# Vector engine's last-batch tail: expert combine, shared-expert add and layer-norm statistics reordered

A Trainium2 kernel in raw Bass, reviewed for correctness before it was run.

## The reference

~~~python
import numpy as np
import jax
import jax.numpy as jnp
def _softmax(x, axis=-1):
    return jax.nn.softmax(x, axis=axis)
def _gelu(x):
    return jax.nn.gelu(x, approximate=True)
def _silu(x):
    return jax.nn.silu(x)
def _sigmoid(x):
    return jax.nn.sigmoid(x)
def _layernorm(x, axis=-1, eps=1e-05):
    m = jnp.mean(x, axis=axis, keepdims=True)
    v = jnp.var(x, axis=axis, keepdims=True)
    return (x - m) / jnp.sqrt(v + eps)
def _scatter_add(tgt, idx, src, axis=0):
    return tgt.at[idx].add(src)
def _segment_sum(src, seg, n):
    return jax.ops.segment_sum(src, seg, n)
kernel_name = 'mk_seq_postln_d1_jaxref_r4_4b3da6'
def setup_inputs(seed: int=0):
    np.random.seed(seed)
    _w = jnp.asarray
    def _L0_attn_setup():
        import jax, jax.numpy as jnp
        import numpy as np
        EMBED = 256
        HEADS = 16
        HDIM = EMBED // HEADS
        B, S = (4, 1024)
        key = jax.random.key(seed)
        ks = jax.random.split(key, 11)
        scale = 1.0 / np.sqrt(EMBED)
        def lin(k):
            return jax.random.uniform(k, (EMBED, EMBED), jnp.float32, -scale, scale)
        def bias(k):
            return jax.random.uniform(k, (EMBED,), jnp.float32, -scale, scale)
        return {'x': jax.random.normal(ks[0], (B, S, EMBED), jnp.float32), 'Wq': lin(ks[1]), 'bq': bias(ks[2]), 'Wk': lin(ks[3]), 'bk': bias(ks[4]), 'Wv': lin(ks[5]), 'bv': bias(ks[6]), 'Wg': lin(ks[7]), 'bg': bias(ks[8]), 'Wo': lin(ks[9]), 'bo': bias(ks[10])}
    _L0_attn_in = _L0_attn_setup()
    def _L0_ffn_setup():
        import jax, jax.numpy as jnp
        import numpy as np
        from jax import lax
        DIM = 256
        N_EXPERTS = 16
        TOPK = 4
        N_GROUPS = 4
        TOPK_GROUPS = 2
        ROUTE_SCALE = 1.0
        INTER = 128
        SHARED_INTER = 2 * INTER
        def _gate(x, gate_w):
            T = x.shape[0]
            logits = x @ gate_w.T
            scores = jax.nn.softmax(logits.astype(jnp.float32), axis=-1)
            original_scores = scores
            g = scores.reshape(T, N_GROUPS, N_EXPERTS // N_GROUPS)
            group_scores = g.max(axis=-1)
            _, gidx = lax.top_k(group_scores, TOPK_GROUPS)
            gmask = jnp.zeros_like(group_scores).at[jnp.arange(T)[:, None], gidx].set(1.0)
            masked = (g * gmask[..., None]).reshape(T, N_EXPERTS)
            _, indices = lax.top_k(masked, TOPK)
            weights = jnp.take_along_axis(original_scores, indices, axis=1)
            weights = weights * ROUTE_SCALE
            return (weights.astype(x.dtype), indices)
        key = jax.random.key(seed)
        ks = jax.random.split(key, 8)
        s = lambda fan_in: 1.0 / np.sqrt(fan_in)
        return {'x': jax.random.normal(ks[0], (2, 256, DIM), dtype=jnp.float32), 'gate_w': jax.random.normal(ks[1], (N_EXPERTS, DIM), dtype=jnp.float32) * s(DIM), 'w1': jax.random.normal(ks[2], (N_EXPERTS, DIM, INTER), dtype=jnp.float32) * s(DIM), 'w2': jax.random.normal(ks[3], (N_EXPERTS, INTER, DIM), dtype=jnp.float32) * s(INTER), 'w3': jax.random.normal(ks[4], (N_EXPERTS, DIM, INTER), dtype=jnp.float32) * s(DIM), 'ws1': jax.random.normal(ks[5], (DIM, SHARED_INTER), dtype=jnp.float32) * s(DIM), 'ws2': jax.random.normal(ks[6], (SHARED_INTER, DIM), dtype=jnp.float32) * s(SHARED_INTER), 'ws3': jax.random.normal(ks[7], (DIM, SHARED_INTER), dtype=jnp.float32) * s(DIM)}
    _L0_ffn_in = _L0_ffn_setup()
    _d = {'L0_attn_x': _L0_attn_in['x'], 'L0_attn_Wq': _L0_attn_in['Wq'], 'L0_attn_bq': _L0_attn_in['bq'], 'L0_attn_Wk': _L0_attn_in['Wk'], 'L0_attn_bk': _L0_attn_in['bk'], 'L0_attn_Wv': _L0_attn_in['Wv'], 'L0_attn_bv': _L0_attn_in['bv'], 'L0_attn_Wg': _L0_attn_in['Wg'], 'L0_attn_bg': _L0_attn_in['bg'], 'L0_attn_Wo': _L0_attn_in['Wo'], 'L0_attn_bo': _L0_attn_in['bo'], 'L0_ffn_gate_w': _L0_ffn_in['gate_w'], 'L0_ffn_w1': _L0_ffn_in['w1'], 'L0_ffn_w2': _L0_ffn_in['w2'], 'L0_ffn_w3': _L0_ffn_in['w3'], 'L0_ffn_ws1': _L0_ffn_in['ws1'], 'L0_ffn_ws2': _L0_ffn_in['ws2'], 'L0_ffn_ws3': _L0_ffn_in['ws3']}
    _x0 = _d['L0_attn_x']
    _d['L0_attn_x'] = jax.random.normal(jax.random.fold_in(jax.random.key(seed), 1), (8, 512, 256), dtype=_x0.dtype)
    del _x0
    return _d
def reference(L0_attn_x, L0_attn_Wq, L0_attn_bq, L0_attn_Wk, L0_attn_bk, L0_attn_Wv, L0_attn_bv, L0_attn_Wg, L0_attn_bg, L0_attn_Wo, L0_attn_bo, L0_ffn_gate_w, L0_ffn_w1, L0_ffn_w2, L0_ffn_w3, L0_ffn_ws1, L0_ffn_ws2, L0_ffn_ws3):
    def _L0_attn_ref(x, Wq, bq, Wk, bk, Wv, bv, Wg, bg, Wo, bo):
        import jax, jax.numpy as jnp
        import numpy as np
        EMBED = 256
        HEADS = 16
        HDIM = EMBED // HEADS
        B, S = (4, 1024)
        b, s, _ = x.shape
        def split_heads(t):
            return t.reshape(b, s, HEADS, HDIM).transpose(0, 2, 1, 3)
        q = split_heads(x @ Wq + bq)
        k = split_heads(x @ Wk + bk)
        v = split_heads(x @ Wv + bv)
        q = jax.nn.elu(q) + 1.0
        k = jax.nn.elu(k) + 1.0
        kv = jnp.einsum('bhsd,bhse->bhde', k, v)
        attn = jnp.einsum('bhsd,bhde->bhse', q, kv)
        attn = attn.transpose(0, 2, 1, 3).reshape(b, s, EMBED)
        gate = jax.nn.sigmoid(x @ Wg + bg)
        out = gate * attn @ Wo + bo
        return out
    def _L0_ffn_ref(x, gate_w, w1, w2, w3, ws1, ws2, ws3):
        import jax, jax.numpy as jnp
        import numpy as np
        from jax import lax
        DIM = 256
        N_EXPERTS = 16
        TOPK = 4
        N_GROUPS = 4
        TOPK_GROUPS = 2
        ROUTE_SCALE = 1.0
        INTER = 128
        SHARED_INTER = 2 * INTER
        def _gate(x, gate_w):
            T = x.shape[0]
            logits = x @ gate_w.T
            scores = jax.nn.softmax(logits.astype(jnp.float32), axis=-1)
            original_scores = scores
            g = scores.reshape(T, N_GROUPS, N_EXPERTS // N_GROUPS)
            group_scores = g.max(axis=-1)
            _, gidx = lax.top_k(group_scores, TOPK_GROUPS)
            gmask = jnp.zeros_like(group_scores).at[jnp.arange(T)[:, None], gidx].set(1.0)
            masked = (g * gmask[..., None]).reshape(T, N_EXPERTS)
            _, indices = lax.top_k(masked, TOPK)
            weights = jnp.take_along_axis(original_scores, indices, axis=1)
            weights = weights * ROUTE_SCALE
            return (weights.astype(x.dtype), indices)
        shape = x.shape
        xt = x.reshape(-1, DIM)
        T = xt.shape[0]
        weights, indices = _gate(xt, gate_w)
        c = jnp.zeros((T, N_EXPERTS), dtype=xt.dtype)
        c = c.at[jnp.arange(T)[:, None], indices].add(weights)
        h1 = jnp.einsum('td,edi->tei', xt, w1)
        h3 = jnp.einsum('td,edi->tei', xt, w3)
        a = jax.nn.silu(h1) * h3
        y = jnp.einsum('tei,eid,te->td', a, w2, c)
        z = jax.nn.silu(xt @ ws1) * (xt @ ws3) @ ws2
        return (y + z).reshape(shape)
    x = L0_attn_x
    x = _layernorm(x + _L0_attn_ref(x, L0_attn_Wq, L0_attn_bq, L0_attn_Wk, L0_attn_bk, L0_attn_Wv, L0_attn_bv, L0_attn_Wg, L0_attn_bg, L0_attn_Wo, L0_attn_bo), axis=-1)
    x = _layernorm(x + _L0_ffn_ref(x, L0_ffn_gate_w, L0_ffn_w1, L0_ffn_w2, L0_ffn_w3, L0_ffn_ws1, L0_ffn_ws2, L0_ffn_ws3), axis=-1)
    return x
_drawn_inputs = setup_inputs
def setup_inputs(seed=0):
    import zlib
    import numpy as np
    out = dict(_drawn_inputs(seed))
    spreads = {}
    factors = {'L0_attn_bq': 5.237, 'L0_attn_bk': 6.473, 'L0_attn_bo': 64.0}
    for name, (base, spread) in spreads.items():
        noise = np.random.default_rng([zlib.crc32(name.encode()), seed]).standard_normal(out[name].shape)
        drawn = base * np.exp(spread * noise) if base else spread * noise
        out[name] = jnp.asarray(drawn.astype(out[name].dtype))
    for name, factor in factors.items():
        out[name] = (out[name] * factor).astype(out[name].dtype)
    return out
~~~

## The kernel before

This version passed the check below.

Parts that the change does not touch are left out, as marked.

~~~python
from contextlib import ExitStack
import concourse.bass as bass
from concourse import mybir
F32 = mybir.dt.float32
HI = mybir.dt.float16
LO = mybir.dt.bfloat16
U32 = mybir.dt.uint32
I32 = mybir.dt.int32
ALU = mybir.AluOpType
ACT = mybir.ActivationFunctionType
AX_X = mybir.AxisListType.X
P = 128
LN_EPS = 1e-5
HDIM = 16
GROUPS = 4
TOP_GROUPS = 2
TOP_K = 4
TAKEN = -1.0
FILLER = -2.0
GATING_STEPS = 16
GATE_SCALE = 64.0
SLOT_STEPS = 3
RANK_AT = 256
LIST_AT = 320
SUM_FROM = 3
GATHER_FROM = 21
GATHER_HEAD = 12
def attention_and_experts(nc: bass.Bass, x, Wq, bq, Wk, bk, Wv, bv, Wg, bg, Wo, bo,
                          gate_w, w1, w2, w3, ws1, ws2, ws3, plan_consts, out):
    NB, S, D = x.shape
    KC = D // P
    TT = S // P
    E, _, INTER = w1.shape
    SHARED = ws1.shape[1] // INTER
    NCH = SHARED + E
    PAIRS = NCH // 2
    NT = NB * TT
    PAIR = 2 * P
    MOST = NB * S // PAIR
    REGION = (MOST + 1) * PAIR
    SLOTS = PAIR + E * REGION
    NPAIR = NT * TOP_K // 2 + E
    CANDS = E * MOST // P
    RING = 4
    EARLY = NB - 1
    GROUPS_OF_PAIRS = NPAIR // RING
    FILLED = 16 * (1 + E)
    assert (P, KC, TT, E, INTER, SHARED) == (128, 2, 4, 16, 128, 2) and NPAIR == RING * GROUPS_OF_PAIRS
    assert NB == 8 and PAIRS == 9 and S == 512 and CANDS == 2 and GROUPS_OF_PAIRS == 2 * (NB + 2)
    def pairs_until(k):
        return TOP_K * P // PAIR * (k + 1) + E - 1
    W13 = 2 * KC * INTER
    WCOLS = W13 + D
    EG = E // GROUPS
    xs_dram = nc.dram_tensor("expert_in", (SLOTS, D), F32, kind="Internal").ap()
    ys_dram = nc.dram_tensor("expert_out", (NPAIR * PAIR, D), F32, kind="Internal").ap()
    with ExitStack() as ctx:
        def sb(name, shape, dt=F32):
            return ctx.enter_context(nc.sbuf_tensor(name, shape, dt))
        def bank(name):
            return ctx.enter_context(nc.psum_tensor(name, [P, 512], F32))
        def sem(name):
            return ctx.enter_context(nc.semaphore(name))
        x_all = sb("x_all", [P, NB, TT, D])
        x_in = sb("x_in", [P, TT, D])
        xT_hi = sb("xT_hi", [P, KC, NB, S], HI)
# ... lines 67 to 99 left out
        wait_pad = sb("wait_pad", [P, 1])
        bn = sb("bn", [P, TT, 6])
        mv = sb("mv", [P, TT, 2])
        var_eps = sb("var_eps", [P, TT])
# ... lines 104 to 117 left out
        g_sel = sb("g_sel", [P, TT, GROUPS])
        masked = sb("masked", [P, TT, E + 8 - TOP_K])
        top8 = sb("top8", [P, TT, 8])
        marked = sb("marked", [P, TT, E + 8 - TOP_K])
        sel_all = sb("sel_all", [P, NB, TT, E], HI)
        c_all = sb("c_all", [P, NB, TT, E])
# ... lines 124 to 146 left out
        slot8 = sb("slot8", [P, NB, TT, 8])
        slots = sb("slots", [P, NB, TT, TOP_K], U32)
        result_of = sb("result_of", [P, NB, TT, TOP_K], U32)
        c_of_slot = sb("c_of_slot", [P, NT, TOP_K])
        pair_chunk = sb("pair_chunk", [1, NPAIR, 1], I32)
        pair_row = sb("pair_row", [1, NPAIR, 1], I32)
# ... lines 153 to 161 left out
        ys = [buf[:, :, :].rearrange(flat)[:, i * 2 * D:(i + 1) * 2 * D].rearrange("p (t d) -> p t d", t=2)
              for buf in (k_exp, q_exp) for i in range(2)]
        y_got = [buf[:, :, :].rearrange(flat).rearrange("p (k d) -> p k d", k=TOP_K) for buf in (q_fm, gate)]
        y_got += [wa_flat[:, i * TOP_K * D:(i + 1) * TOP_K * D].rearrange("p (k d) -> p k d", k=TOP_K)
                  for i in range(2)]
        o_sb = gated[:, :, :].rearrange(flat).rearrange("p (t d) -> p t d", t=TT)
# ... lines 168 to 220 left out
        at_hi_ready, at_lo_ready = sem("at_hi_ready"), sem("at_lo_ready")
        ys_ready, ys_copied, combined = sem("ys_ready"), sem("ys_copied"), sem("combined")
        h1_ready, h3_ready, silu_ready = sem("h1_ready"), sem("h3_ready"), sem("silu_ready")
        a_ready, a_hi_ready, a_lo_ready = sem("a_ready"), sem("a_hi_ready"), sem("a_lo_ready")
        down_done, shared_added = sem("down_done"), sem("shared_added")
        out_ready = sem("out_ready")
        def stage_sources(m):
            if isinstance(m, int) and m == 0:
                return [(ws1[:, s * INTER:(s + 1) * INTER], ws3[:, s * INTER:(s + 1) * INTER],
                         ws2[s * INTER:(s + 1) * INTER, :]) for s in range(SHARED)]
# ... lines 231 to 235 left out
        def _(sp):
# ... lines 237 to 287 left out
            for b in range(NB):
                sp.wait_ge(dispatched[b], 16 * TT * TOP_K)
            sp.wait_ge(zero_filled, FILLED)
            sp.wait_ge(kv_summed, NB)
# ... lines 292 to 300 left out
        def _(pool):
# ... lines 302 to 333 left out
            def dispatch(some):
                for k, j in some:
                    b, t = k // TT, k % TT
                    if t == 0 and j == 0:
                        pool.wait_ge(slots_ready, b + 1)
                        pool.wait_ge(x1_ready, b + 1)
                    pool.indirect_dma_start(xs_dram, bass.IndirectOffsetOnAxis(ap=slots[:, b, t, j:j + 1], axis=0),
                                            x_all[:, b, t, :], None).then_inc(dispatched[b], 16)
            def product_done(step):
                if step % 2 == 0 or step < 4:
# ... lines 344 to 346 left out
            def gather(k):
# ... lines 348 to 351 left out
                if k >= RING:
                    pool.wait_ge(combined, TOP_K * (k - RING + 1))
                for j in range(TOP_K):
                    n = TOP_K * k + j
                    if n == GATHER_HEAD + TT * TOP_K * b and 0 < b:
                        rstd_of(NB + b - 1)
                    step = 2 * GATHER_FROM + n
                    if step < 2 * NPAIR:
                        product_done(step)
                    pool.indirect_dma_start(y_got[i][:, j, :], None, ys_dram[0:pairs_until(k) * PAIR, :],
                                            bass.IndirectOffsetOnAxis(ap=result_of[:, b, t, j:j + 1], axis=0)
                                            ).then_inc(y_gathered[i], 16)
            rows = [(k, j) for k in range(NT) for j in range(TOP_K)]
            for b in range(3):
                rstd_of(b)
# ... lines 367 to 372 left out
            for b in range(3, NB):
# ... lines 374 to 393 left out
                send_after(attended, KC * b + 2)
            for g in range(SHARED * EARLY):
                send_after(h1_ready, g + 1, 2)
                if g == 1:
                    rstd_of(NB - 1)
                else:
                    send_after(h3_ready, g + 1, 2)
                if g >= 4 and g % 2 == 1:
                    send_after(down_done, (g - 3) // 2, 1)
            dispatch(rows[sent:])
# ... lines 404 to 411 left out
        def _(act):
# ... lines 413 to 423 left out
            def normalize_x1(b):
                act.wait_ge(rstd_ready, b + 1)
                for t in range(TT):
                    last = act.activation(x_all[:, b, t, :], x_all[:, b, t, :], ACT.Identity, bias=shift[:, t:t + 1],
                                          scale=rstd[:, t:t + 1])
                last.then_inc(x1_ready, 1)
# ... lines 430 to 514 left out
            routing_exp(NB - 1)
            for g in range(3, SHARED * EARLY):
                shared(g)
            def xst_hi(g, r):
# ... lines 519 to 533 left out
            def final_norm(b, t):
                if t == 0:
                    act.wait_ge(rstd_ready, NB + b + 1)
                    if late(b, 1):
                        act.wait_ge(out_stored, 16 * b)
                last = act.activation(o_sb[:, t, :], x_all[:, b, t, :], ACT.Identity, bias=shift[:, t:t + 1],
                                      scale=rstd[:, t:t + 1])
                if t == TT - 1:
# ... lines 542 to 562 left out
            def two_groups(q, norm=None, store=None, last=False):
                for i in range(2 * RING):
                    pair(RING * q + i, i % RING, q + i // RING, not (last and i >= 2 * RING - 2))
                    if store is not None and i == 1:
                        store_out(store)
                    if norm is not None and i >= RING:
                        final_norm(norm, i - RING)
            act.wait_ge(k_ready, NB)
# ... lines 571 to 585 left out
            store_out(b)
            for g in range(SHARED * EARLY, SHARED * NB):
                shared(g)
            for n in range(b + 1, NB):
# ... lines 590 to 593 left out
        def _(dve):
# ... lines 595 to 611 left out
            def norm_moments(ln):
                dve.wait_ge(bn_ready, ln + 1)
                dve.memset(wait_pad[:, :], 0.0)
                for t in range(TT):
                    last = dve.bn_aggr(mv[:, t, :], bn[:, t, :])
                last.then_inc(mv_ready, 1)
            def x_plus_bias(b):
                dve.wait_ge(x_transposed, KC * (b + 1))
                dve.tensor_tensor(x_all[:, b, :, :], x_in[:, :, :],
                                  b_o[:, :].unsqueeze(1).to_broadcast([P, TT, D]), ALU.add).then_inc(x_biased, 1)
            def split_lo(m):
# ... lines 623 to 625 left out
            def residual(b, has_prev):
# ... lines 627 to 629 left out
                for h in range(2):
                    dve.wait_ge(wo_projected, 2 * b + h + 1)
                    dve.tensor_tensor(x_all[:, b, 2 * h:2 * h + 2, :],
                                      y_bank[h][:, :].rearrange("p (t d) -> p t d", t=2),
                                      x_all[:, b, 2 * h:2 * h + 2, :], ALU.add).then_inc(residual_ready, 1)
                    dve.wait_ge(residual_ready, 2 * b + h + 1)
                    for t in range(2 * h, 2 * h + 2):
                        last = dve.bn_stats(bn[:, t, :], x_all[:, b, t, :])
                last.then_inc(bn_ready, 1)
                norm_moments(b)
# ... lines 640 to 650 left out
            def routing_tail(b):
# ... lines 652 to 686 left out
                dve.wait_ge(gating_step, at + 14)
                dve.memset(top8[:, :, TOP_K:], FILLER).then_inc(gating_step, 1)
                dve.wait_ge(gating_step, at + 15)
                dve.memset(wait_pad[:, :], 0.0)
# ... lines 691 to 697 left out
            def assign_slots(b):
# ... lines 699 to 713 left out
                dve.wait_ge(slots_step, at + 3)
                dve.tensor_scalar(slots[:, b, :, :], slot8[:, b, :, 0:TOP_K], 1.0, None, ALU.subtract).then_inc(slots_ready, 1)
            def plan_pairs(part):
                if part == 0:
# ... lines 718 to 752 left out
            def place_results(part):
# ... lines 754 to 793 left out
                if part == 7 + MOST:
                    dve.wait_ge(place_step, 2 * MOST + 7)
                    dve.tensor_scalar(result_of[:, :, :, :].rearrange("p b t k -> p (b t) k"),
                                      slot8[:, :, :, 0:TOP_K].rearrange("p b t k -> p (b t) k"), float(PAIR + 1), None,
                                      ALU.subtract).then_inc(results_ready, 1)
            def weigh_slots(i, part):
                rows = slice(8 * i, 8 * (i + 1))
                by_slot = [P, 8, TOP_K, E]
                match = work[:, 0:8 * TOP_K * E].rearrange("p (t k e) -> p t k e", t=8, k=TOP_K)
                at = 2 * i
                if part == 0:
# ... lines 805 to 807 left out
                    dve.tensor_tensor(match, slot_of[:, :, :, :].rearrange("p b t e -> p (b t) e")[:, rows, :].unsqueeze(2).to_broadcast(by_slot),
                                      slot8[:, :, :, 0:TOP_K].rearrange("p b t k -> p (b t) k")[:, rows, :].unsqueeze(3).to_broadcast(by_slot),
                                      ALU.is_equal).then_inc(weight_step, 1)
                if part == 1:
# ... lines 812 to 820 left out
                if prev2:
                    routing_tail(b - 2)
                if prev:
                    residual(b - 1, prev2)
                if nxt:
                    xt_lo(b + 1)
                    x_plus_bias(b + 1)
                dve.wait_ge(kv_taken, TT * (b + 1))
                dve.scalar_tensor_tensor(kv[:, :, 0:D], k_exp[:, :, :], 1.0, kv[:, :, 0:D],
                                         ALU.min, ALU.add).then_inc(k_ready, 1)
                if early is not None:
                    split_lo(early)
                for c in range(KC):
                    dve.wait_ge(q_exp_ready, KC * b + c + 1)
                    dve.scalar_tensor_tensor(q_fm[:, c, :], q_exp[:, c, :], 1.0, q_fm[:, c, :],
                                             ALU.min, ALU.add).then_inc(q_ready, 1)
                if prev:
                    x1t_lo(b - 1)
                if not prev:
                    dve.wait_ge(gw_hi_ready, 1)
                    dve.scalar_tensor_tensor(gwT_lo, y_bank[0][:, 0:KC * E].rearrange("p (c e) -> p c e", c=KC), GATE_SCALE,
                                             gwT_hi, ALU.mult, ALU.subtract).then_inc(gw_lo_ready, 1)
                dve.wait_ge(kv_summed, b + 1)
                if prev:
                    dve.wait_ge(attended, KC * b)
                sums = kv_bank[0][:, :].rearrange("p (c n) -> p c n", c=KC)
                dve.tensor_tensor(kv_heads[:, :, :], sums[:, :, 0:P], head_mask[:, :, :], ALU.mult).then_inc(kv_masked, 1)
                dve.wait_ge(kv_masked, b + 1)
                for c in range(KC):
                    last = dve.scalar_tensor_tensor(kv_heads[:, c, :], bias_heads[:, c, :], sums[:, c, P:P + 1],
                                                    kv_heads[:, c, :], ALU.mult, ALU.add)
                last.then_inc(kv_heads_ready, 1)
                if prev:
                    routing_head(b - 1)
                if prev2:
                    assign_slots(b - 2)
                if late_split is not None:
                    split_lo(late_split)
            for c in range(KC):
                last = dve.memset(kv[:, :, D + c * (P + 1) + P:D + (c + 1) * (P + 1)], 1.0)
            dve.memset(ones[:, :], 1.0).then_inc(v_ones_ready, 1)
            xt_lo(0)
            def weights_lo(k):
                half = slice(2 * D * k, 2 * D * (k + 1))
                dve.wait_ge(wa_hi_ready, k + 1)
                dve.tensor_tensor(wa_lo[:, :, half], wa_stage[:, :, half], wa_hi[:, :, half],
                                  ALU.subtract).then_inc(wa_lo_ready, 1)
            weights_lo(0)
            dve.wait_ge(bk_hi_ready, 1)
            dve.tensor_tensor(bk_lo[:, :], b_kv[0:1, 0:D], bk_hi[:, :], ALU.subtract).then_inc(bk_lo_ready, 1)
            weights_lo(1)
            dve.wait_ge(small_loaded, 16 * 7)
            x_plus_bias(0)
            dve.wait_ge(const_ready, 6)
            dve.tensor_tensor(bias_heads[:, :, :], head_mask[:, :, :], b_kv[:, D:].rearrange("p (c n) -> p c n", c=KC),
                              ALU.mult).then_inc(bias_heads_ready, 1)
            def count_consts():
                dve.wait_ge(wa_lo_ready, 2)
                dve.memset(wa_flat[:, 0:2 * D], 0.0).then_inc(zeros_ready, 1)
                dve.tensor_copy(before[:, :], before_f).then_inc(count_consts_ready, 1)
                dve.tensor_copy(next_slot[:, 0, :], region_start).then_inc(prefixed, 1)
                dve.tensor_copy(cand_hi[:, :], cand_number).then_inc(count_consts_ready, 1)
                dve.memset(begun[:, :, 0:1], 0.0)
            batch(0, False, False, True, early=0)
            count_consts()
            batch(1, True, False, True, late_split=1)
            for b in range(2, 5):
                batch(b, True, True, True, early=2 * b - 2, late_split=2 * b - 1)
            batch(5, True, True, True, early=PAIRS - 1)
            batch(6, True, True, True)
            batch(7, True, True, False)
            apply_gate(NB - 1, True)
            def shared_hidden(g):
                dve.wait_ge(silu_ready, g + 1)
                dve.wait_ge(h3_ready, g + 1)
                if g > 0:
                    dve.wait_ge(a_lo_ready, g)
                dve.tensor_tensor(a_act, h_banks[g % 2][1][:, :], s_act, ALU.mult).then_inc(a_ready, 1)
                dve.wait_ge(a_hi_ready, g + 1)
                dve.tensor_tensor(a_lo[g % 4][:, :], a_act, a_hi[g % 4][:, :], ALU.subtract).then_inc(a_lo_ready, 1)
            def add_shared(n):
                dve.wait_ge(dispatched[n], 16 * TT * TOP_K)
                dve.wait_ge(down_done, n + 1)
                for h in range(2):
                    last = dve.tensor_tensor(x_all[:, n, 2 * h:2 * h + 2, :],
                                             y_bank[h][:, :].rearrange("p (t d) -> p t d", t=2),
                                             x_all[:, n, 2 * h:2 * h + 2, :], ALU.add)
                last.then_inc(shared_added, 1)
            shared_hidden(0)
            residual(NB - 1, True)
            shared_hidden(1)
            routing_tail(NB - 2)
            x1t_lo(NB - 1)
            shared_hidden(2)
            routing_head(NB - 1)
            assign_slots(NB - 2)
            shared_hidden(3)
            routing_tail(NB - 1)
            add_shared(0)
            shared_hidden(4)
            assign_slots(NB - 1)
            plan_pairs(0)
            plan_pairs(1)
            shared_hidden(5)
            add_shared(1)
            plan_pairs(2)
            plan_pairs(3)
            shared_hidden(6)
            plan_pairs(4)
            shared_hidden(7)
            add_shared(2)
            placed = 0
            for n in range(4, EARLY):
                for g in range(SHARED * n, SHARED * (n + 1)):
                    shared_hidden(g)
                    for part in range(placed, placed + 3):
                        place_results(part)
                    placed += 3
                add_shared(n - 1)
            add_shared(EARLY - 1)
            dve.wait_ge(shared_added, EARLY)
            def xst_lo(g, r):
                dve.wait_ge(xst_hi_ready, g + 1)
                dve.tensor_tensor(xsT_lo[r][:, :, :], t_bank[r % 2][:, :].rearrange("p (c n) -> p c n", c=KC),
                                  xsT_hi[r][:, :, :], ALU.subtract).then_inc(xst_lo_ready, 1)
            def pair(g, r, ahead=True, add=(), parts=()):
                if ahead:
                    xst_lo(g + 2, (r + 2) % RING)
                dve.wait_ge(pair_silu_ready, g + 1)
                if late(g, 1):
                    dve.wait_ge(at_lo_ready, g)
                dve.tensor_tensor(a_pair, h_banks[r % 2][0][:, 2 * P:], s_pair, ALU.mult).then_inc(pair_a_ready, 1)
                if add:
                    combine(*add[0])
                for part in parts:
                    part[0](*part[1:])
                dve.wait_ge(at_hi_ready, g + 1)
                dve.tensor_tensor(aT_lo[r % 2][:, :], a_pair, aT_hi[r % 2][:, :], ALU.subtract).then_inc(at_lo_ready, 1)
                if add:
                    combine(*add[1])
            def combine(b, t, j):
                if j == 0:
                    dve.wait_ge(y_gathered[t], 16 * TOP_K * (b + 1))
                if late(b, 1) or t > 0 or j > 0:
                    dve.wait_ge(combined, TOP_K * (TT * b + t) + j)
                weight = c_of_slot[:, TT * b + t, j:j + 1]
                dve.scalar_tensor_tensor(x_all[:, b, t, :], y_got[t][:, j, :], weight, x_all[:, b, t, :],
                                         ALU.mult, ALU.add).then_inc(combined, 1)
                if j == TOP_K - 1:
                    dve.wait_ge(combined, TOP_K * (TT * b + t + 1))
                    dve.memset(wait_pad[:, :], 0.0)
                    last = dve.bn_stats(bn[:, t, :], x_all[:, b, t, :])
                    if t == TT - 1:
                        last.then_inc(bn_ready, 1)
                        if late(b, 1):
                            dve.wait_ge(rstd_ready, NB + b)
                        norm_moments(NB + b)
            def two_groups(q, b=None, parts=(), last=False):
                for i in range(2 * RING):
                    add = [(b, i // 2, 2 * (i % 2) + j) for j in range(2)] if b is not None else ()
                    pair(RING * q + i, i % RING, not (last and i >= 2 * RING - 2), add,
                         parts[i] if i < len(parts) else ())
            places = [[(place_results, k)] for k in range(placed, 8 + MOST)]
            weighs = [(weigh_slots, i, k) for i in range(NB // 2) for k in range(3)]
            parts = places + [weighs[i:i + 1] for i in range(len(weighs))]
            xst_lo(0, 0)
            xst_lo(1, 1)
            for i in range(SUM_FROM):
                two_groups(2 * i, parts=parts[8 * i:8 * i + 8])
            dve.wait_ge(c_of_slot_ready, NB // 2)
            two_groups(2 * SUM_FROM, 0)
            with dve.Fori(1, NPAIR // 8 - SUM_FROM - 1) as b:
                two_groups(2 * (SUM_FROM + b), b)
            summed = NPAIR // 8 - SUM_FROM
            two_groups(GROUPS_OF_PAIRS - 2, summed - 1, last=True)
            for g in range(SHARED * EARLY, SHARED * NB):
                shared_hidden(g)
            add_shared(EARLY)
            dve.wait_ge(shared_added, NB)
            for b in range(summed, NB):
                for t in range(TT):
                    for j in range(TOP_K):
                        combine(b, t, j)
        @block.tensor
        def _(pe):
            def product(dst, sta_hi, sta_lo, mov_hi, mov_lo, start, stop):
                pe.matmul(dst, sta_hi, mov_hi, start=start, stop=False)
                pe.matmul(dst, sta_hi, mov_lo, start=False, stop=False)
                return pe.matmul(dst, sta_lo, mov_hi, start=False, stop=stop)
            def transpose_x(src, done):
                for c in range(KC):
                    for t in range(TT):
                        last = pe.transpose(t_bank[c][:, t * P:(t + 1) * P], src[:, t, c * P:(c + 1) * P],
                                            ident[:, :])
                    last.then_inc(done, 1)
            def project_kv(b, t):
                if not (isinstance(b, int) and b == 0) or t >= 2:
                    pe.wait_ge(kv_taken, TT * b + t - 1)
                if not (isinstance(b, int) and b == 0) and t == 0:
                    pe.wait_ge(kv_heads_ready, b)
                tok = slice(t * P, (t + 1) * P)
                for c in range(KC):
                    if c == KC - 1:
                        pe.matmul(kv_bank[t % 2][:, 0:D], ones[0:1, :], bk_hi[:, :], start=False, stop=False)
                        pe.matmul(kv_bank[t % 2][:, 0:D], ones[0:1, :], bk_lo[:, :], start=False, stop=False)
                    last = product(kv_bank[t % 2][:, :], xT_hi[:, c, b, tok], xT_lo[:, c, b, tok],
                                   wa_hi[:, c, 0:2 * D], wa_lo[:, c, 0:2 * D], c == 0, c == KC - 1)
                last.then_inc(kv_projected, 1)
            def project_features(b, m, col, done):
                cols = slice(col + m * P, col + (m + 1) * P)
                for c in range(KC):
                    last = product(qg_bank[m][:, :], wa_hi[:, c, cols], wa_lo[:, c, cols],
                                   xT_hi[:, c, b, :], xT_lo[:, c, b, :], c == 0, c == KC - 1)
                last.then_inc(done, 1)
            def project_out(b):
                for h in range(2):
                    pe.wait_ge(gated_ready, KC * (b + 1))
                    for t in range(2 * h, 2 * h + 2):
                        for c in range(KC):
                            last = pe.matmul(y_bank[h][:, (t % 2) * D:(t % 2 + 1) * D],
                                             gated[:, c, t * P:(t + 1) * P], wo_sb[:, c, :],
                                             start=c == 0, stop=c == KC - 1)
                    last.then_inc(wo_projected, 1)
            def sum_kv(b):
                pe.wait_ge(k_ready, b + 1)
                for c in range(KC):
                    for t in range(TT):
                        last = pe.matmul(kv_bank[0][:, c * D:c * D + P + 1], kv[:, t, c * P:(c + 1) * P],
                                         kv[:, t, D + c * (P + 1):D + (c + 1) * (P + 1)], start=t == 0, stop=t == TT - 1)
                last.then_inc(kv_summed, 1)
            def attend(b):
                pe.wait_ge(kv_heads_ready, b + 1)
                pe.wait_ge(q_ready, KC * (b + 1))
                for c in range(KC):
                    pe.matmul(y_bank[c][:, :], kv_heads[:, c, :], q_fm[:, c, :], start=True,
                              stop=True).then_inc(attended, 1)
            def route(b):
                for t in range(TT):
                    dst = t_bank[1][:, 2 * t * E:2 * (t + 1) * E]
                    for c in range(KC):
                        hi, lo = xT_hi[:, c, b, t * P:(t + 1) * P], xT_lo[:, c, b, t * P:(t + 1) * P]
                        pe.matmul(dst, hi, gwT_both[:, c, :], start=c == 0, stop=False)
                        last = pe.matmul(dst, lo, gwT_both[:, c, :], start=False, stop=c == KC - 1)
                last.then_inc(logits_ready, 1)
            def count_tokens(b):
                pe.wait_ge(c_ready, b + 1)
                counts = t_bank[1][:, 2 * TT * E:4 * TT * E].rearrange("p (t e) -> p t e", e=E)
                chosen = sel_all[:, b, :, :]
                pe.matmul(counts[:, 0:TT, :], before[:, :], chosen, start=True, stop=False)
                for u in range(TT - 1):
                    pe.matmul(counts[:, u + 1:TT, :], ones[:, :],
                              chosen[:, u:u + 1, :].to_broadcast([P, TT - 1 - u, E]), start=False, stop=u == TT - 2)
                for u in range(TT):
                    last = pe.matmul(counts[:, TT + u:, :], ones[:, :],
                                     chosen[:, u:u + 1, :].to_broadcast([P, TT - u, E]), start=u == 0, stop=u == TT - 1)
                last.then_inc(counted, 1)
            def rank_candidates():
                pe.wait_ge(begun_ready, 1)
                rank = t_bank[1][:, RANK_AT:RANK_AT + CANDS * NT].rearrange("p (k b) -> p k b", k=CANDS)
                pe.matmul(rank, before[:, :], first_in[:, :, :], start=True, stop=False)
                for k in range(CANDS):
                    pe.matmul(rank, ones[:, :], begun[:, k:k + 1, 0:NT].to_broadcast([P, CANDS, NT]), start=False, stop=False)
                pe.matmul(rank[:, 1, :], ones[:, :], first_in[:, 0, :], start=False, stop=True).then_inc(ranked, 1)
            def list_pairs():
                pe.wait_ge(cand_at_ready, 1)
                for k in range(CANDS):
                    pe.matmul(t_bank[1][0:1, LIST_AT:LIST_AT + NPAIR], cand_hi[:, CANDS:], cand_at[:, k, :],
                              start=k == 0, stop=k == CANDS - 1)
                for k in range(CANDS):
                    pe.matmul(t_bank[1][0:1, LIST_AT + NPAIR:LIST_AT + 2 * NPAIR], cand_hi[:, k:k + 1], cand_at[:, k, :],
                              start=k == 0, stop=k == CANDS - 1)
                for k in range(CANDS):
                    last = pe.matmul(t_bank[0][:, k * P:(k + 1) * P], ones[:, :], pos_diag[:, k, :], start=True, stop=True)
                last.then_inc(listed, 1)
            def transpose_gates():
                pe.wait_ge(small_loaded, 16 * 7)
                for c in range(KC):
                    last = pe.transpose(y_bank[0][:, c * E:(c + 1) * E], gw_sb[:, c * P:(c + 1) * P], ident[0:E, 0:E])
                last.then_inc(gw_transposed, 1)
            def batch(b, prev, prev2, nxt):
                pe.wait_ge(xt_lo_ready, KC * (b + 1))
                project_kv(b, 0)
                project_kv(b, 1)
                if prev:
                    project_out(b - 1)
                project_kv(b, 2)
                project_kv(b, 3)
                if not prev:
                    transpose_gates()
                    pe.wait_ge(wa_lo_ready, 2)
                if nxt:
                    pe.wait_ge(x_loaded, 16 * (b + 2))
                if prev2:
                    pe.wait_ge(x1t_lo_ready, KC * (b - 1))
                    pe.wait_ge(gating_step, GATING_STEPS * (b - 2) + 1)
                    pe.wait_ge(prefixed, b - 1)
                if nxt:
                    transpose_x(x_in, x_transposed)
                if prev:
                    pe.wait_ge(gate_ready, KC * b)
                project_features(b, 0, 2 * D, q_projected)
                project_features(b, 1, 2 * D, q_projected)
                if nxt:
                    pe.wait_ge(xt_lo_ready, KC * (b + 2))
                if prev:
                    pe.wait_ge(x1_ready, b)
                    transpose_x(x_all[:, b - 1, :, :], x1_transposed)
                pe.wait_ge(q_exp_ready, KC * b + 1)
                project_features(b, 0, 3 * D, g_projected)
                sum_kv(b)
                pe.wait_ge(q_exp_ready, KC * b + 2)
                project_features(b, 1, 3 * D, g_projected)
                if prev:
                    pe.wait_ge(x1t_lo_ready, KC * b)
                    if prev2:
                        if isinstance(b, int) and b == 2:
                            pe.wait_ge(count_consts_ready, 2)
                        count_tokens(b - 2)
                    route(b - 1)
                    pe.wait_ge(residual_ready, 2 * b)
                else:
                    pe.wait_ge(gw_lo_ready, 1)
                attend(b)
# ... lines 1144 to 1187 left out
            pe.wait_ge(prefixed, NB - 1)
            transpose_x(x_all[:, NB - 1, :, :], x1_transposed)
            up(3, 1, 1)
            pe.wait_ge(x1t_lo_ready, KC * NB)
# ... lines 1192 to 1204 left out
            down(2)
            for n in range(4, EARLY):
                up(SHARED * n, n, 0)
                up(SHARED * n + 1, n, 1)
                down(n - 1)
            down(EARLY - 1)
            def transpose_xs(g, r, use):
                pe.wait_ge(xs_loaded[r], 16 * use)
# ... lines 1213 to 1242 left out
            def two_groups(q, last=False):
                chunks = [chunk_of(RING * q)]
                for i in range(2 * RING):
                    g, r = RING * q + i, i % RING
                    pe.wait_ge(xst_lo_ready, g + 1)
                    if not (last and i >= 2 * RING - 2):
                        transpose_xs(g + 2, (r + 2) % RING, q + 1 + (i + 2) // RING)
                    up_pair(g, r, chunks[i])
# ... lines 1251 to 1260 left out
            transpose_xs(1, 1, 1)
            pe.wait_ge(a_ready, SHARED * EARLY)
            pe.wait_ge(shared_added, EARLY)
            two_groups(0)
            with pe.Fori(1, GROUPS_OF_PAIRS // 2 - 1) as q2:
                two_groups(2 * q2)
            chunks = two_groups(GROUPS_OF_PAIRS - 2, last=True)
            pe.wait_ge(pair_a_ready, NPAIR - 1)
            up(SHARED * EARLY, EARLY, 0)
            for i in range(2):
                down_pair(NPAIR - 2 + i, RING - 2 + i, chunks[i])
            pe.wait_ge(pair_a_ready, NPAIR)
            up(SHARED * EARLY + 1, EARLY, 1)
            pe.wait_ge(ys_copied, NPAIR)
            for n in range(EARLY + 1, NB):
                up(SHARED * n, n, 0)
                up(SHARED * n + 1, n, 1)
                down(n - 1)
            down(NB - 1)
_INS = ["L0_attn_x", "L0_attn_Wq", "L0_attn_bq", "L0_attn_Wk", "L0_attn_bk", "L0_attn_Wv", "L0_attn_bv",
        "L0_attn_Wg", "L0_attn_bg", "L0_attn_Wo", "L0_attn_bo", "L0_ffn_gate_w", "L0_ffn_w1", "L0_ffn_w2",
        "L0_ffn_w3", "L0_ffn_ws1", "L0_ffn_ws2", "L0_ffn_ws3"]
def _plan_constants(np, batches, pairs_of_batch, experts):
    most, pairs = batches * pairs_of_batch // TOP_K, batches * pairs_of_batch + experts
    blocks = most + 1
    cand = np.arange(P)
# ... lines 1287 to 1296 left out
def kernel(**inputs):
# ... lines 1298 to 1303 left out
    experts = inputs["L0_ffn_gate_w"].shape[0]
    sources = dict(inputs, plan_consts=_plan_constants(_np, batches, tokens * TOP_K // (2 * P), experts))
    for name in _INS + ["plan_consts"]:
        a = _np.ascontiguousarray(sources[name])
        arrays[f"in_{name}"] = a
        args.append(nc.dram_tensor(f"in_{name}", a.shape, mybir.dt.from_np(a.dtype), kind="ExternalInput").ap())
    shape = arrays["in_L0_attn_x"].shape
    args.append(nc.dram_tensor("out_0", shape, F32, kind="ExternalOutput").ap())
# ... lines 1312 to 1315 left out
~~~

## The change

The last batch (index `EARLY`) used to wait for its shared-expert product before any gathered expert rows were added to it. The change adds the expert rows of its first two token tiles while the tensor engine is still computing that product. It then adds the shared product to all four tiles, takes the statistics of the first two, and combines the other two tiles as before. A `stats` flag on `combine` holds the statistics of the early tiles back until their sums are complete.

~~~diff
--- before.py
+++ after.py
@@ -957,17 +957,17 @@
                 dve.wait_ge(at_hi_ready, g + 1)
                 dve.tensor_tensor(aT_lo[r % 2][:, :], a_pair, aT_hi[r % 2][:, :], ALU.subtract).then_inc(at_lo_ready, 1)
                 if add:
                     combine(*add[1])
-            def combine(b, t, j):
+            def combine(b, t, j, stats=True):
                 if j == 0:
                     dve.wait_ge(y_gathered[t], 16 * TOP_K * (b + 1))
                 if late(b, 1) or t > 0 or j > 0:
                     dve.wait_ge(combined, TOP_K * (TT * b + t) + j)
                 weight = c_of_slot[:, TT * b + t, j:j + 1]
                 dve.scalar_tensor_tensor(x_all[:, b, t, :], y_got[t][:, j, :], weight, x_all[:, b, t, :],
                                          ALU.mult, ALU.add).then_inc(combined, 1)
-                if j == TOP_K - 1:
+                if j == TOP_K - 1 and stats:
                     dve.wait_ge(combined, TOP_K * (TT * b + t + 1))
                     dve.memset(wait_pad[:, :], 0.0)
                     last = dve.bn_stats(bn[:, t, :], x_all[:, b, t, :])
                     if t == TT - 1:
@@ -994,14 +994,19 @@
             summed = NPAIR // 8 - SUM_FROM
             two_groups(GROUPS_OF_PAIRS - 2, summed - 1, last=True)
             for g in range(SHARED * EARLY, SHARED * NB):
                 shared_hidden(g)
+            for t in range(2):
+                for j in range(TOP_K):
+                    combine(EARLY, t, j, stats=False)
+            dve.wait_ge(combined, TOP_K * (TT * EARLY + 2))
             add_shared(EARLY)
             dve.wait_ge(shared_added, NB)
-            for b in range(summed, NB):
-                for t in range(TT):
-                    for j in range(TOP_K):
-                        combine(b, t, j)
+            for t in range(2):
+                dve.bn_stats(bn[:, t, :], x_all[:, EARLY, t, :])
+            for t in range(2, TT):
+                for j in range(TOP_K):
+                    combine(EARLY, t, j)
         @block.tensor
         def _(pe):
             def product(dst, sta_hi, sta_lo, mov_hi, mov_lo, start, stop):
                 pe.matmul(dst, sta_hi, mov_hi, start=start, stop=False)
~~~

## The check

The check is the build for the chip, then a run in the instruction-level simulator with its race detector on. The run must end, and the outputs must be finite and agree with the reference within bounds. The ways it can end:

A. it passes
B. a data race: two accesses to the same memory (SBUF, PSUM or DRAM) that nothing orders, a PSUM bank conflict among them
C. a semaphore race: a wait that different increments can meet, or an increment or clear that is not ordered with a wait and can change what the wait sees
D. deadlock or hang: instructions wait on each other for ever, whether the build finds the cycle, the simulator stops, or the run times out
E. NaN or inf turns up in an output or on the way
F. wrong values: finite, but they differ from the reference by more than the check allows
G. a read of memory that was never written or still holds another tile's data, or an access out of bounds
H. the build refuses the kernel: no space, an operand or instruction that the hardware rules do not allow, or a check of the builder such as low-precision accumulation
I. the chip stops the program with an error

## The review, before the run

Constants first. NB is 8, TT 4, TOP_K 4, EARLY 7 and NPAIR 80. So `summed` is 10 - 3 = 7, and the old `range(summed, NB)` covered batch 7 only. Writing `EARLY` for it loses no batch.

**Ordering against the dispatch DMAs (least trust).** Before, `add_shared(7)` waited on `dispatched[7]` before the first write to `x_all[:, 7]` in this phase. Now `combine(7, 0, 0)` writes `x_all[:, 7, 0]` ahead of that wait, and the dispatch DMAs read those rows.
- The order still holds transitively. SP waits `dispatched[b]` for all eight batches and `zero_filled`, the precondition for loading from `xs_dram`.
- The loads feed `xs_loaded`, the PE transposes, `xst_hi_ready` and the vector engine's own `xst_lo`, all long before the tail.
- `y_gathered` also lies downstream of the same chain.
- The SP load lines are not shown, but a load of `xs_dram` without that order would already have raced.

**Other users of `x_all[:, 7]`.** PE's transpose of batch 7 is far earlier and is followed by `x1t_lo(NB - 1)`. The shown products take their activations from `xT_hi` and `xT_lo`. ACT's `final_norm(7)` waits `rstd_ready` 16, which follows the last moments.

**Read-modify-write chain on tiles 0 and 1.** Each combine waits for `combined` to reach the count before it: 112 to 119. With `stats=False` the wait after j = 3 is skipped, but `combine(7, 1, 0)` waits 116. After the loop, `dve.wait_ge(combined, TOP_K * (TT * EARLY + 2))` is 120, exactly the increments issued by then. Only then does `add_shared` read the tiles.

**Shared add to statistics.** The increment sits on the second half-add, while `bn_stats` of tiles 0 and 1 reads the first half-add's output. In-order completion on one engine covers this, and the old code relied on it when `combine(7, 0, 0)` followed the same wait. No `wait_pad` memset stands before these `bn_stats`. `residual` also goes straight from its wait to `bn_stats`, so none is required.

**Tiles 2 and 3.** They receive the shared product first, then the combines. `combine(7, 2, 0)` waits `combined` 120, already met, and the total still ends at 128.

**`bn`, `mv`.** `norm_moments(14)` ran inside the last `two_groups`, so its `bn_aggr` reads of `bn` completed before `shared_added` reached 8. `bn_ready` still gets one increment for the batch, from tile 3, and reaches the 16 that `norm_moments(15)` wants. All four `bn` rows are written before it. The `rstd_ready` 15 wait before overwriting `mv` remains.

**Deadlock.** The vector engine now needs `y_gathered[0]` and `y_gathered[1]` at 512 before the shared add.
- Gathers 28 to 31 need `combined` of at most 112, reached by `combine(6, 3, 3)` in the last `two_groups`.
- Their `product_done` steps go up to 159, pair 79. Its activations come from vector work already issued, and PE runs `down_pair` before the final `down`.
- The `rstd_of(14)` before gather 31 needs moments already issued.
- `down(7)` needs `a_lo_ready` 16, given by `shared_hidden(15)` ahead of the combines.
- No shown wait outside DVE needs `shared_added` 8, so no cycle appears.

**Gather buffers.** `y_got[0]` and `y_got[1]` get their last fill at 28 and 29. No later gather reuses them, so earlier reads only help.

**PSUM.** `y_bank` is read by `add_shared` after `down_done` 8. PE wrote it after `ys_copied` 80, and no later product uses it.

**Python and shapes.** `last` in `combine` is bound and used only under the `stats` branch. The calls from `pair` still pass three arguments. The new `bn_stats` operands have the shapes used inside `combine`.

**Numerics.** Only the order of fp32 additions changes on two tiles. Statistics are taken on complete sums for every tile.

Chances: A 93%, B 2.5%, C 1%, D 1.5%, E 0.3%, F 0.8%, G 0.3%, H 0.4%, I 0.2%.

Forecast: A

## The result

The version passed the check.

## An earlier try

An earlier version of this change failed with a data race:

~~~text
RaceCondition: Single-core race (core 0)
READ(x_all) without proper synchronization with prior op WRITE(x_all) which is DVE instruction #1092, but this READ is only synchronized with DVE instructions through #1091.
Prior Instruction I-4975 : DVE TensorScalarPtr wait:S[combined]>=119 out=[dt.float32@x_all_set+7424:[[8192, 128], [1, 256]]] in=[dt.float32@gate_set+768:[[1024, 128], [1, 256]], dt.float32@c_of_slot_set+119:[[128, 128], [1, 1]], dt.float32@x_all_set+7424:[[8192, 128], [1, 256]]] op0=AluOpType.mult reverse0=False op1=AluOpType.add reverse1=False apply_transpose=False is_tensor_scalar_addr=False is_scalar_tensor_tensor=True is_tensor_tensor_scan=False negate_second_output=False  update:S[combined]++1
Current Instruction I-4978 : DVE TensorTensor wait:S[down_done]>=8 out=[dt.float32@x_all_set+7168:[[8192, 128], [1, 512]]] in=[dt.float32@y0_set:[[512, 128], [1, 512]], dt.float32@x_all_set+7168:[[8192, 128], [1, 512]]] op=AluOpType.add 
~~~

From that version to this one:

~~~diff
--- before.py
+++ after.py
@@ -992,18 +992,19 @@
             with dve.Fori(1, NPAIR // 8 - SUM_FROM - 1) as b:
                 two_groups(2 * (SUM_FROM + b), b)
             summed = NPAIR // 8 - SUM_FROM
             two_groups(GROUPS_OF_PAIRS - 2, summed - 1, last=True)
             for g in range(SHARED * EARLY, SHARED * NB):
                 shared_hidden(g)
             for t in range(2):
                 for j in range(TOP_K):
                     combine(EARLY, t, j, stats=False)
+            dve.wait_ge(combined, TOP_K * (TT * EARLY + 2))
             add_shared(EARLY)
             dve.wait_ge(shared_added, NB)
             for t in range(2):
                 dve.bn_stats(bn[:, t, :], x_all[:, EARLY, t, :])
             for t in range(2, TT):
                 for j in range(TOP_K):
                     combine(EARLY, t, j)
         @block.tensor
         def _(pe):
~~~

## Which parts matter

Each of these was run through the same check:

- the change without its part at lines 969 to 969 (from `if j == TOP_K - 1:`) of the kernel before: failed with a data race ("RaceCondition: Single-core race (core 0) / WRITE(x_all) without proper synchronization with prior op READ(x_all) which is DVE instruction #1096, but this WRITE is only synchronized with DVE instructions through #1094. / Prior Instruction I-4981 : DVE BNStats out=[dt.float32@bn_set+6:[[24, 128], [1, 6]]] in=[dt.float32@x_all_set+7424:[[8192, 128], [1, 256]]] ")
- the change without its part at lines 998 to 1003 (from `add_shared(EARLY)`) of the kernel before: passed the check

## Why

The change moves eight `combine` calls ahead of `add_shared(EARLY)`, so two kinds of access to tiles 0 and 1 of batch 7 need a new order. The runs bear on both.

**Last combine before the shared add.** Each `combine` reads and writes `x_all` and raises `combined` by one. For batch 7 and tile 1, `TOP_K * (TT * b + t) + j` gives waits of 116 to 119. The fourth combine therefore starts at 119 and brings the count to 120.
- `combine(7, 1, 0)` waits for 116, so all of tile 0 is ordered. Nothing inside the loop waits for the last combine of tile 1.
- `dve.wait_ge(combined, TOP_K * (TT * EARLY + 2))` is 4 × 30 = 120 and closes that gap.
- The earlier try lacked only this line and failed. Its prior write shows `wait:S[combined]>=119` and `x_all_set+7424`, which is 7 × 1024 + 256, the start of tile 1. The racing read is the first half of `add_shared`, at +7168 over 512 columns.
- The `down_done` wait before that read orders it after PE work, not after that DVE write. Program order on the vector engine did not satisfy the race detector here.

**Statistics before the shared add.** `if j == TOP_K - 1 and stats:` keeps `bn_stats` out of the early combines. The run without that edit failed on the opposite hazard: the `bn_stats` of tile 1 (output `bn_set+6`) read `x_all`, and a later write was ordered only through #1094.
- The numbers fit. The last combine is #1092 in the earlier try. Tile 0's memset and `bn_stats` would move it to #1094, and tile 1's would be #1095 and #1096.
- The wait for 120 proves the combine done, but not the read behind it, since `bn_stats` raises no semaphore there.
- The next write to tile 1 in code order is the first half of `add_shared`. The printed message does not show the writer.
- The `bn` rows themselves would be rewritten after the shared add, so this failure is about order, not about a wrong final statistic.

**Shared add to the new statistics.** `last.then_inc(shared_added, 1)` is on the second half-add, while tiles 0 and 1 come from the first. The detector's wording, "through #1091", treats a synchronized instruction as covering the earlier ones on that engine. So `dve.wait_ge(shared_added, NB)` covers both halves, and also the earlier `bn_aggr` reads of `bn`. Leaving it out should race in the same way as the earlier try; not run.

**Counts.** `combined` ends at 128, with eight combines before the shared add and eight after. Tile 3 still gives the only `bn_ready` increment of the batch, and all four `bn` rows are written before it.

**Progress.** Tiles 0 and 1 need gathers 28 and 29, which need `combined` at 100 and 104. Those values come from batch 6, before the tail. The vector engine passes `shared_hidden(15)` before the combines, and that needs PE work issued after the last `down_pair`. The run ended, so no cycle exists in the simulator.

The run without the tail rewrite passed, but it shows little: `stats` then always keeps its default and the old tail runs.

Not settled: the order of the dispatch DMAs against the earlier writes rests partly on lines left out and on the pass. Whether the reordering saves time is not shown.

## On a chip

The simulator pass does not show how the vector engine's own write-to-read timing behaves on silicon. The Trainium skill's page "VectorE: DVE Perf Modes" reports that a read right after a same-engine write, with no semaphore and no operation between, can see stale data; here the new wait on `combined` and the kept wait on `shared_added` stand between, and the second half-add also separates the first from `bn_stats`. Nothing shown ran on a chip.

## The review in hindsight

The forecast was right. The deciding step was the count on `combined`: the review noted that "With `stats=False` the wait after j = 3 is skipped", found 116 covering tile 0, and matched the new wait of 120 with "exactly the increments issued by then". The earlier try shows that this line is what separates a pass from a data race.

There is one real gap. The review looked at `stats` for the skipped wait, the binding of `last` and the numbers ("Statistics are taken on complete sums for every tile") and did not say that the flag also removes a read of tile 1 of `x_all` that no semaphore would order before the shared add. The run without it failed with a race on that read. The place marked as least trusted, the dispatch DMAs, is not where either failing run broke.

The claim that one increment on the second half-add covers the first is in line with the pass and with the detector's "through #" wording.

## What to carry to other kernels

When vector-engine updates of one buffer are reordered, find the wait or explicit drain that orders the last update of the old group before the first of the new one; a wait chained from one update to the next by itself leaves the final one open. In these runs the race detector did not count program order on the vector engine as order, for a read after a write or for a write after a read. When a statistics or other read-only step is left between two writers, check that a wait or an explicit drain proves the read done, because a count raised by the writer before it does not.
